# A change to a kernel

A Trainium2 kernel in raw Bass for eight cores. Each change is traced through the code before it is run; then its result is given, and at the end why.

## The inputs

From the reference program:

~~~python
kernel_name = 'mk_seq_postln_d1_jaxref_4096_abcd1f'
def setup_inputs(seed: int = 0):
    np.random.seed(seed)
    _w = jnp.asarray
    def _L0_attn_setup():
        import jax, jax.numpy as jnp
        import numpy as np
        B, T, D = (1, 2048, 4096)
        H, G = (32, 8)
        HD = D // H
        REP = H // G
        KV_DIM = 2 * HD * G
        key = jax.random.key(seed)
        k0, k1, k2, k3 = jax.random.split(key, 4)
        x = jax.random.normal(k0, (B, T, D), dtype=jnp.float32)
        Wq = jax.random.normal(k1, (D, D), dtype=jnp.float32) * 0.02
        Wkv = jax.random.normal(k2, (D, KV_DIM), dtype=jnp.float32) * 0.02
        Wo = jax.random.normal(k3, (D, D), dtype=jnp.float32) * 0.02
        bo = jnp.zeros((D,), dtype=jnp.float32)
        return {'x': x, 'Wq': Wq, 'Wkv': Wkv, 'Wo': Wo, 'bo': bo}
    _L0_attn_in = _L0_attn_setup()
    def _L0_ffn_setup():
        import jax, jax.numpy as jnp
        import numpy as np
        B_, S, D_IN, D_OUT = (4, 2048, 4096, 4096)
        N, RANK, ALPHA = (8, 16, 32)
        SCALE = ALPHA / RANK
        key = jax.random.key(seed)
        kx, ka, kb, kw, kbias = jax.random.split(key, 5)
        x = jax.random.normal(kx, (B_, S, D_IN), dtype=jnp.float32)
        lora_A = jax.random.normal(ka, (N, RANK, D_IN), dtype=jnp.float32) * (1.0 / np.sqrt(D_IN))
        lora_B = jax.random.normal(kb, (N, D_OUT, RANK), dtype=jnp.float32) * (1.0 / np.sqrt(RANK))
        W = jax.random.normal(kw, (D_OUT, D_IN), dtype=jnp.float32) * (1.0 / np.sqrt(D_IN))
        bias = jax.random.normal(kbias, (D_OUT,), dtype=jnp.float32) * 0.01
        lora_weights = jnp.full((N,), 1.0 / N, dtype=jnp.float32)
        return {'x': x, 'lora_A': lora_A, 'lora_B': lora_B, 'W': W, 'bias': bias, 'lora_weights': lora_weights}
    _L0_ffn_in = _L0_ffn_setup()
    _d = {
        "L0_attn_x": _L0_attn_in["x"],
        "L0_attn_Wq": _L0_attn_in["Wq"],
        "L0_attn_Wkv": _L0_attn_in["Wkv"],
        "L0_attn_Wo": _L0_attn_in["Wo"],
        "L0_attn_bo": _L0_attn_in["bo"],
        "L0_ffn_lora_A": _L0_ffn_in["lora_A"],
        "L0_ffn_lora_B": _L0_ffn_in["lora_B"],
        "L0_ffn_W": _L0_ffn_in["W"],
        "L0_ffn_bias": _L0_ffn_in["bias"],
        "L0_ffn_lora_weights": _L0_ffn_in["lora_weights"],
    }
    _x0 = _d["L0_attn_x"]
    _d["L0_attn_x"] = jax.random.normal(jax.random.fold_in(jax.random.key(seed), 1), (4, 2048, 4096), dtype=_x0.dtype)
    del _x0
    return _d
~~~

## The kernel

This version passes the check below.

~~~python
import numpy as np
from contextlib import ExitStack
import concourse.bass as bass
import concourse.mybir as mybir
from concourse.bass_utils import run_bass_kernel_spmd
F32 = mybir.dt.float32
BF16 = mybir.dt.bfloat16
U8 = mybir.dt.uint8
AF = mybir.ActivationFunctionType
ALU = mybir.AluOpType
D = 4096
DC = 32
B = 4
T = 2048
TOK = 1024
H = 32
QTS = 8
NXT = 32
XW = 256
NB = 8
FW = 512
SM_SCALE = 1.0 / float(np.sqrt(128.0))
EPS = 1e-5
MASK_NEG = -1.0e30
LORA_SCALE = 2.0
SCRATCH = 4096
ARENA_BYTES = 223232
OFF_KV = 0
OFF_XM = 65536
OFF_WQ = 131072
OFF_CTX0 = 147456
OFF_S_BIG = (155648, 163840)
OFF_S_SMALL = 172032
OFF_P_BIG = (176128, 180224)
OFF_P_SMALL = (184320, 186368)
OFF_PT_BIG = (188416, 196608)
OFF_PT_SMALL = (203776, 206848)
OFF_MASK = 210944
OFF_SMALL = 212992
OFF_Q = (215040, 219136)
OFF_WKV = 147456
OFF_XT = (65536, 81920, 98304, 114688, 180224, 196608)
OFF_WB = (65536, 98304)
OFF_XCH = (131072, 133120, 135168, 137216)
OFF_BBC = (139264, 141312)
OFF_RST = (143360, 145408)
OFF_ROW = (155648, 172032)
OFF_YROW = (188416, 196608)
OFF_LBT32 = 155648
OFF_HB = 204800
OFF_LAT = 57344
OFF_LBTB = 215040
_CACHED = {}
TILE_ORDER = ([(t, e, jj) for t in range(3) for e in range(2) for jj in range(4)]
              + [(3, 1, jj) for jj in range(4)] + [(3, 0, jj) for jj in range(4)])
FIRST_TILES = (7, 0, 6, 1, 5, 2, 4, 3)
def x_slot(i):
    return (i + 2) % 6
def x_turn(i):
    return sum(1 for k in range(i) if x_slot(k) == x_slot(i))
def task_tile(n):
    return FIRST_TILES[n] if n < 8 else n % 8
def build_nc():
    nc = bass.Bass("TRN2", target_bir_lowering=False, dynamic_dma_scratch_size=SCRATCH)
    d_xs = nc.dram_tensor("xs", [NXT, 128, DC, XW], F32, kind="ExternalInput").ap()
    d_xo = nc.dram_tensor("xo", [QTS, NB, 128, FW], F32, kind="ExternalInput").ap()
    d_wq = nc.dram_tensor("wq", [H, 128, DC, 128], F32, kind="ExternalInput").ap()
    d_wo = nc.dram_tensor("wo", [NB, 128, DC, FW], F32, kind="ExternalInput").ap()
    d_wt = nc.dram_tensor("wt", [NB, 128, DC, FW], F32, kind="ExternalInput").ap()
    d_wkv = nc.dram_tensor("wkv", [128, DC, 512], F32, kind="ExternalInput").ap()
    d_lat = nc.dram_tensor("lat", [128, DC, 128], F32, kind="ExternalInput").ap()
    d_lbt = nc.dram_tensor("lbt", [128, D], F32, kind="ExternalInput").ap()
    d_lw = nc.dram_tensor("lw", [128, 1], F32, kind="ExternalInput").ap()
    d_bo = nc.dram_tensor("bo", [NB, FW], F32, kind="ExternalInput").ap()
    d_bi = nc.dram_tensor("bi", [NB, FW], F32, kind="ExternalInput").ap()
    d_mask = nc.dram_tensor("mask", [128, 384], F32, kind="ExternalInput").ap()
    d_out = nc.dram_tensor("out", [QTS, 128, D], F32, kind="ExternalOutput").ap()
    d_r1 = nc.dram_tensor("r1sc", [QTS, NB, 128, FW], F32, kind="Internal").ap()
    d_r2 = nc.dram_tensor("r2sc", [QTS, NB, 128, FW], F32, kind="Internal").ap()
    arena = nc.alloc_sbuf_tensor("arena", [128, ARENA_BYTES], U8).ap()
    def vbf(off, cols):
        return arena[:, off:off + 2 * cols].bitcast(BF16)
    def vf32(off, cols):
        return arena[:, off:off + 4 * cols].bitcast(F32)
    kv = vbf(OFF_KV, 32768).rearrange("p (g t w c) -> p g t w c", g=2, t=4, w=2)
    wkv = vbf(OFF_WKV, DC * 512)
    xt = [vbf(o, DC * XW) for o in OFF_XT]
    xm = vbf(OFF_XM, 4 * DC * XW).rearrange("p (s k c) -> p s k c", s=4, k=DC)
    wq = [vbf(OFF_WQ + 8192 * s, DC * 128) for s in range(2)]
    s_big = [vf32(o, 2048) for o in OFF_S_BIG]
    s_small = vf32(OFF_S_SMALL, 1024)
    p_big = [vbf(o, 2048) for o in OFF_P_BIG]
    p_small = [vbf(o, 1024) for o in OFF_P_SMALL]
    pt_big = [vbf(OFF_PT_BIG[0], 16 * 256), vbf(OFF_PT_BIG[1], 14 * 256)]
    pt_small = [vbf(OFF_PT_SMALL[0], 6 * 256), vbf(OFF_PT_SMALL[1], 8 * 256)]
    mask = vbf(OFF_MASK, 384)
    qb = [[vbf(OFF_Q[s] + 2048 * i, TOK) for i in range(2)] for s in range(2)]
    ctx0 = vbf(OFF_CTX0, 4 * TOK).rearrange("p (k c) -> p k c", k=4)
    ctxr = vbf(OFF_KV, 28 * TOK).rearrange("p (k c) -> p k c", k=28)
    def ctx(k):
        return ctx0[:, k, :] if k < 4 else ctxr[:, k - 4, :]
    wb = [vbf(o, DC * FW) for o in OFF_WB]
    xch = [vf32(o, FW) for o in OFF_XCH]
    bbc = [vf32(o, FW) for o in OFF_BBC]
    rst = [vf32(o, FW) for o in OFF_RST]
    row = [vf32(o, D) for o in OFF_ROW]
    yrow = [vbf(o, D) for o in OFF_YROW]
    lbt32 = vf32(OFF_LBT32, D)
    hb = vbf(OFF_HB, TOK)
    lat = vbf(OFF_LAT, DC * 128)
    lbtb = vbf(OFF_LBTB, D)
    small = vf32(OFF_SMALL, 512)
    bn = small[:, 0:384].rearrange("p (i b s) -> p i b s", i=QTS, b=NB)
    eps = small[:, 384:385]
    lw = small[:, 385:386]
    mv = small[:, 386:402].rearrange("p (i s) -> p i s", i=QTS)
    sd = small[:, 402:410]
    rstd = small[:, 410:418]
    nmr = small[:, 418:426]
    mx = small[:, 426:434]
    mx1 = small[:, 434:438]
    ls = small[:, 438:446]
    li = small[:, 446:454]
    with ExitStack() as es:
        P = [es.enter_context(nc.psum_tensor(f"P{i}", [128, 1024], F32))[:] for i in range(4)]
        names = (
            [f"x{i}" for i in range(6)] + [f"x0p{i}" for i in range(4)] + [f"wkv{i}" for i in range(4)]
            + ["wq0", "wq1", "mask", "ini", "lat", "lbt", "bbc0", "bbc1"]
            + [f"tr{i}" for i in range(4)]
            + [f"wb{s}{i}" for s in range(2) for i in range(4)]
            + [f"xch{i}" for i in range(4)] + ["rst0", "rst1", "row0", "row1", "r1c0", "r1c1", "yt0", "yt1", "out0", "out1"]
            + ["t_kv", "t_q", "t_s", "t_pv", "t_g", "t_h",
               "a_kv", "a_q", "a_exp", "a_ctx", "a_h", "a_sd", "a_y",
               "v_ini", "v_kv", "v_s", "v_l", "v_p", "v_xb", "v_r", "v_bn", "v_mv", "v_rs", "v_nm", "v_y", "v_lb"]
        )
        S = {n: es.enter_context(nc.semaphore(n)) for n in names}
        def kv_acc(i, a):
            return P[(i % 2) * 2 + a // 2][:, (a % 2) * 512:(a % 2) * 512 + 256]
        def s_ps(n):
            return P[n % 2]
        def q_ps(n):
            return P[2][:, (n % 2) * 512:(n % 2) * 512 + 512]
        PV_BIG = P[3][:, 0:256]
        PV_SMALL = P[3][:, 512:768]
        def step_tiles(d):
            return 7 - d % 4, d % 4
        def pieces(d):
            sb, ss = step_tiles(d)
            big, sml = (2 * sb + 2) * 128, (2 * ss + 2) * 128
            return [(0, sb, 0, 1024, 1), (0, ss, 0, sml, 0), (0, sb, 1024, big - 1024, 1),
                    (1, sb, 0, 1024, 3), (1, ss, 0, sml, 2), (1, sb, 1024, big - 1024, 3)]
        def q_task(n):
            p, r = n // 4, n % 4
            if p == 15:
                return 2 * p + r % 2, r // 2
            return 2 * p + r // 2, r % 2
        def pool_program(g):
            for c in range(4):
                g.dma_start(out=wkv.rearrange("p (k w) -> p k w", k=DC)[:, 8 * c:8 * c + 8, :],
                            in_=d_wkv[:, 8 * c:8 * c + 8, :]).then_inc(S["wkv%d" % c], 16)
                g.dma_start(out=xt[x_slot(0)].rearrange("p (k w) -> p k w", k=DC)[:, 8 * c:8 * c + 8, :],
                            in_=d_xs[0][:, 8 * c:8 * c + 8, :]).then_inc(S["x0p%d" % c], 16)
            for i in range(1, NXT):
                if i >= 6:
                    g.wait_ge(S["t_kv"], 4 * (i - 6) + 4)
                g.dma_start(out=xt[x_slot(i)].rearrange("p (k w) -> p k w", k=DC),
                            in_=d_xs[i]).then_inc(S["x%d" % x_slot(i)], 16)
                if i >= 26 and i < 28:
                    g.dma_start(out=wq[i - 26].rearrange("p (k w) -> p k w", k=DC),
                                in_=d_wq[i - 26]).then_inc(S["wq%d" % (i - 26)], 16)
            g.wait_ge(S["t_kv"], 4 * NXT)
            g.dma_start(out=mask, in_=d_mask).then_inc(S["mask"], 16)
            for h in range(2, H):
                g.wait_ge(S["t_q"], 2 * (h - 2) + 2)
                g.dma_start(out=wq[h % 2].rearrange("p (k w) -> p k w", k=DC),
                            in_=d_wq[h]).then_inc(S["wq%d" % (h % 2)], 16)
            for b in range(2 * NB):
                src = d_wo[b] if b < NB else d_wt[b - NB]
                dst = wb[b % 2].rearrange("p (k w) -> p k w", k=DC)
                if b == 0:
                    g.wait_ge(S["t_q"], 62)
                elif b == 1:
                    g.wait_ge(S["t_q"], 64)
                else:
                    g.wait_ge(S["t_g"], 8 * (b - 1))
                for c in range(4):
                    g.dma_start(out=dst[:, 8 * c:8 * c + 8, :],
                                in_=src[:, 8 * c:8 * c + 8, :]).then_inc(S["wb%d%d" % (b % 2, c)], 16)
                if b == 2:
                    g.wait_ge(S["t_pv"], 128)
                    g.dma_start(out=lat.rearrange("p (k w) -> p k w", k=DC), in_=d_lat).then_inc(S["lat"], 16)
        def pe_program(t):
            for i in range(NXT):
                x = xt[x_slot(i)]
                if i == 0:
                    for c in range(4):
                        t.wait_ge(S["wkv%d" % c], 16)
                        t.wait_ge(S["x0p%d" % c], 16)
                        for a in range(4):
                            for kc in range(8 * c, 8 * c + 8):
                                if a < 2:
                                    mm = t.matmul(kv_acc(i, a), wkv[:, kc * 512 + a * 128:kc * 512 + a * 128 + 128],
                                                  x[:, kc * XW:(kc + 1) * XW], start=(kc == 0), stop=(kc == DC - 1))
                                else:
                                    mm = t.matmul(kv_acc(i, a), x[:, kc * XW + (a - 2) * 128:kc * XW + (a - 1) * 128],
                                                  wkv[:, kc * 512 + 256:kc * 512 + 512], start=(kc == 0), stop=(kc == DC - 1))
                            if c == 3:
                                mm.then_inc(S["t_kv"], 1)
                    continue
                t.wait_ge(S["x%d" % x_slot(i)], 16 * (x_turn(i) + (0 if x_slot(i) == x_slot(0) else 1)))
                for a in range(4):
                    if i >= 2 and a < 2:
                        t.wait_ge(S["a_kv"], 2 * (i - 2) + a + 1)
                    if i >= 2 and a >= 2:
                        t.wait_ge(S["v_kv"], 2 * (i - 2) + a - 1)
                    for kc in range(DC):
                        if a < 2:
                            mm = t.matmul(kv_acc(i, a), wkv[:, kc * 512 + a * 128:kc * 512 + a * 128 + 128],
                                          x[:, kc * XW:(kc + 1) * XW], start=(kc == 0), stop=(kc == DC - 1))
                        else:
                            mm = t.matmul(kv_acc(i, a), x[:, kc * XW + (a - 2) * 128:kc * XW + (a - 1) * 128],
                                          wkv[:, kc * 512 + 256:kc * 512 + 512], start=(kc == 0), stop=(kc == DC - 1))
                    mm.then_inc(S["t_kv"], 1)
            def q_products():
                for n in range(64):
                    h, hf = q_task(n)
                    t.wait_ge(S["wq%d" % (h % 2)], 16 * (h // 2 + 1))
                    if n < 2:
                        t.wait_ge(S["a_kv"], 2 * NXT)
                        t.wait_ge(S["v_kv"], 2 * NXT)
                    else:
                        t.wait_ge(S["a_q"], n - 1)
                    out = q_ps(n).rearrange("p (s c) -> p s c", s=2)
                    for kc in range(DC):
                        mm = t.matmul(out, wq[h % 2][:, kc * 128:(kc + 1) * 128], xm[:, 2 * hf:2 * hf + 2, kc, :],
                                      start=(kc == 0), stop=(kc == DC - 1))
                        if kc == DC - 1:
                            mm.then_inc(S["t_q"], 1)
                        yield
            def g_products(n, k0, k1):
                b, i = n // 8, task_tile(n)
                out = q_ps(n)
                if k0 == 0:
                    if n < 2:
                        t.wait_ge(S["a_q"], 64)
                    else:
                        t.wait_ge(S["v_r"], n - 1)
                for kc in range(k0, k1):
                    if n % 8 == 0 and kc % 8 == 0:
                        t.wait_ge(S["wb%d%d" % (b % 2, kc // 8)], 16 * (b // 2 + 1))
                    if n < 8 and kc == 30:
                        t.wait_ge(S["a_ctx"], 2 * (60 + min(i, 7 - i)) + (1 if i >= 4 else 2))
                    if b == NB and kc == 0:
                        t.wait_ge(S["yt%d" % (i % 2)], 32 * (i // 2 + 1))
                    last = kc == DC - 1 and b < NB
                    mm = t.matmul(out, ctx(kc)[:, i * 128:(i + 1) * 128], wb[b % 2][:, kc * FW:(kc + 1) * FW],
                                  start=(kc == 0), stop=last)
                    if last:
                        mm.then_inc(S["t_g"], 1)
                    yield
                if b >= NB:
                    if n == 8 * NB:
                        t.wait_ge(S["v_lb"], 1)
                        t.wait_ge(S["a_h"], 1)
                    if n == 8 * NB + 4:
                        t.wait_ge(S["a_h"], 2)
                    t.matmul(out, hb[:, i * 128:(i + 1) * 128], lbtb[:, (b - NB) * FW:(b - NB + 1) * FW],
                             start=False, stop=True).then_inc(S["t_g"], 1)
                    yield
            def some(products, n):
                for _ in range(n):
                    next(products)
            def pv(d, small_one):
                p = d // 4
                g = p // 2
                sb, ss = step_tiles(d)
                if small_one:
                    tile, out, pt = ss, PV_SMALL, pt_small[d % 2]
                    t.wait_ge(S["tr0"], 16 * (d + 1))
                    t.wait_ge(S["tr2"], 16 * (d + 1))
                    if d >= 1:
                        t.wait_ge(S["a_ctx"], 2 * (d - 1) + 2)
                else:
                    tile, out, pt = sb, PV_BIG, pt_big[d % 2]
                    t.wait_ge(S["tr1"], 16 * (d + 1))
                    t.wait_ge(S["tr3"], 16 * (d + 1))
                    if d >= 1:
                        t.wait_ge(S["a_ctx"], 2 * (d - 1) + 1)
                for kc in range(2 * tile + 2):
                    mm = t.matmul(out, kv[:, g // 4, g % 4, 1, kc * 128:(kc + 1) * 128], pt[:, kc * 256:(kc + 1) * 256],
                                  start=(kc == 0), stop=(kc == 2 * tile + 1))
                mm.then_inc(S["t_pv"], 1)
            def scores(d, c):
                hh, tile, k0, nk, _ = pieces(d)[c]
                n = 6 * d + c
                p = d // 4
                g = p // 2
                if n < 2:
                    t.wait_ge(S["a_kv"], 2 * NXT)
                    t.wait_ge(S["v_kv"], 2 * NXT)
                else:
                    t.wait_ge(S["v_s"], n - 1)
                if d % 4 == 0 and c == 0:
                    t.wait_ge(S["a_q"], 4 * p + 4)
                for w0 in range(0, nk, 512):
                    w1 = min(nk, w0 + 512)
                    masked = c % 3 != 0 and w1 == nk
                    mm = t.matmul(s_ps(n)[:, w0:w1], qb[p % 2][hh][:, tile * 128:(tile + 1) * 128],
                                  kv[:, g // 4, g % 4, 0, k0 + w0:k0 + w1], start=True, stop=not masked)
                if c % 3 != 0:
                    if n == 1:
                        t.wait_ge(S["mask"], 16)
                    mm = t.matmul(s_ps(n)[:, nk - 256:nk], mask[:, 256:384], mask[:, 0:256], start=False, stop=True)
                mm.then_inc(S["t_s"], 1)
            q = q_products()
            some(q, 128)
            early = [g_products(0, 0, 30), g_products(1, 0, 30), g_products(0, 30, 32), g_products(1, 30, 32)]
            for d in range(64):
                for c in range(6):
                    scores(d, c)
                    if d < 60:
                        some(q, (4, 4, 6, 6, 4, 8)[c])
                    elif d < 62:
                        some(early[d - 60], 5)
                    elif d == 62 and c >= 4:
                        some(early[c - 2], 2)
                    if d >= 2 and c < 2:
                        pv(d - 2, c == 1)
            pv(62, False)
            pv(62, True)
            for n in range(2, 4):
                some(g_products(n, 0, 32), 32)
            pv(63, False)
            pv(63, True)
            for n in range(4, 64):
                some(g_products(n, 0, 32), 32)
            for n in range(64, 128):
                if n in (64, 68):
                    hf = (n - 64) // 4
                    t.wait_ge(S["lat"], 16)
                    t.wait_ge(S["yt0"], 32 * (2 + 2 * hf))
                    t.wait_ge(S["yt1"], 32 * (2 + 2 * hf))
                    for kc in range(DC):
                        mm = t.matmul(P[0][:, hf * 512:hf * 512 + 512], lat[:, kc * 128:(kc + 1) * 128],
                                      ctx(kc)[:, hf * 512:hf * 512 + 512], start=(kc == 0), stop=(kc == DC - 1))
                    mm.then_inc(S["t_h"], 1)
                some(g_products(n, 0, 32), 33)
        def act_program(sc):
            for i in range(NXT):
                t, e, jj = TILE_ORDER[i]
                for a in range(2):
                    sc.wait_ge(S["t_kv"], 4 * i + a + 1)
                    dst = kv[:, a, t, 0, :].rearrange("p (k c) -> p k c", k=16)[:, 4 * jj + e:4 * jj + e + 3:2, :]
                    sc.copy(dst, kv_acc(i, a).rearrange("p (u c) -> p u c", u=2)).then_inc(S["a_kv"], 1)
            def q_out(n):
                h, hf = q_task(n)
                p = h // 2
                sc.wait_ge(S["t_q"], n + 1)
                if n % 4 == 0 and p >= 2:
                    sc.wait_ge(S["t_s"], 24 * (p - 1))
                sc.copy(qb[p % 2][h % 2][:, hf * 512:hf * 512 + 512], q_ps(n)).then_inc(S["a_q"], 1)
            def ctx_out(d, small_one):
                p = d // 4
                sb, ss = step_tiles(d)
                tile, src = (ss, PV_SMALL) if small_one else (sb, PV_BIG)
                sc.wait_ge(S["t_pv"], 2 * d + (2 if small_one else 1))
                k = 2 * p
                both = ctx0[:, k:k + 2, :] if k < 4 else ctxr[:, k - 4:k - 2, :]
                sc.copy(both[:, :, tile * 128:(tile + 1) * 128],
                        src.rearrange("p (u c) -> p u c", u=2)).then_inc(S["a_ctx"], 1)
            def exp_row(d, cls):
                sb, ss = step_tiles(d)
                hh = cls // 2
                last_piece = (1, 2, 4, 5)[cls]
                n = (2 * ss + 2) * 128 if cls % 2 == 0 else (2 * sb + 2) * 128
                src = s_small if cls % 2 == 0 else s_big[hh]
                dst = p_small[hh] if cls % 2 == 0 else p_big[hh]
                col = (d % 2) * 4 + cls
                sc.wait_ge(S["v_s"], 6 * d + last_piece + 1)
                if d >= 1:
                    sc.wait_ge(S["tr%d" % cls], 16 * d)
                sc.activation(dst[:, 0:n], src[:, 0:n], AF.Exp, bias=mx[:, col:col + 1], scale=-1.0,
                              accum_out=ls[:, col:col + 1]).then_inc(S["a_exp"], 1)
            for n in range(4):
                q_out(n)
            for d in range(64):
                if d >= 2:
                    ctx_out(d - 2, False)
                exp_row(d, 0)
                if d >= 2:
                    ctx_out(d - 2, True)
                exp_row(d, 1)
                exp_row(d, 2)
                exp_row(d, 3)
                if d < 60:
                    q_out(4 + d)
            for d in (62, 63):
                ctx_out(d, False)
                ctx_out(d, True)
            for i in range(QTS):
                sc.wait_ge(S["v_mv"], i + 1)
                sc.activation(sd[:, i:i + 1], mv[:, i, 1:2], AF.Sqrt, bias=eps, scale=1.0).then_inc(S["a_sd"], 1)
                sc.wait_ge(S["v_nm"], i + 1)
                if i >= 2:
                    sc.wait_ge(S["yt%d" % (i % 2)], 32 * (i // 2))
                sc.activation(yrow[i % 2][:, 2048:4096], row[i % 2][:, 2048:4096], AF.Identity,
                              bias=nmr[:, i:i + 1], scale=rstd[:, i:i + 1]).then_inc(S["a_y"], 1)
            for hf in range(2):
                sc.wait_ge(S["t_h"], hf + 1)
                sc.copy(hb[:, hf * 512:hf * 512 + 512], P[0][:, hf * 512:hf * 512 + 512]).then_inc(S["a_h"], 1)
            for i in range(QTS):
                sc.wait_ge(S["v_mv"], QTS + i + 1)
                sc.activation(sd[:, i:i + 1], mv[:, i, 1:2], AF.Sqrt, bias=eps, scale=1.0).then_inc(S["a_sd"], 1)
                sc.wait_ge(S["v_nm"], QTS + i + 1)
                sc.activation(row[i % 2][:, 2048:4096], row[i % 2][:, 2048:4096], AF.Identity,
                              bias=nmr[:, i:i + 1], scale=rstd[:, i:i + 1]).then_inc(S["a_y"], 1)
        def dve_program(v):
            v.memset(eps, EPS).then_inc(S["v_ini"], 1)
            for i in range(NXT):
                t, e, jj = TILE_ORDER[i]
                for u in range(2):
                    kc = 2 * (2 * jj + u) + e
                    v.wait_ge(S["t_kv"], 4 * i + 2 + u + 1)
                    v.tensor_copy(kv[:, :, t, 1, kc * 128:(kc + 1) * 128],
                                  kv_acc(i, 2 + u).rearrange("p (g c) -> p g c", g=2)).then_inc(S["v_kv"], 1)
            def shifted(d, c):
                hh, tile, k0, nk, cls = pieces(d)[c]
                n = 6 * d + c
                col = (d % 2) * 4 + cls
                v.wait_ge(S["t_s"], n + 1)
                if cls == 0 and d >= 1:
                    v.wait_ge(S["a_exp"], 4 * (d - 1) + 3)
                if cls == 2:
                    v.wait_ge(S["a_exp"], 4 * d + 1)
                if cls % 2 == 1 and k0 == 0 and d >= 1:
                    v.wait_ge(S["a_exp"], 4 * (d - 1) + cls + 1)
                if cls % 2 == 1 and k0 == 0:
                    v.tensor_scalar(s_big[hh][:, 0:1024], s_ps(n)[:, 0:1024], -SM_SCALE, None, ALU.mult, ALU.min,
                                    accum_out=mx1[:, cls:cls + 1]).then_inc(S["v_s"], 1)
                elif cls % 2 == 1:
                    v.wait_ge(S["v_s"], n - 1)
                    v.tensor_scalar(s_big[hh][:, 1024:1024 + nk], s_ps(n)[:, 0:nk], -SM_SCALE, mx1[:, cls:cls + 1],
                                    ALU.mult, ALU.min, accum_out=mx[:, col:col + 1]).then_inc(S["v_s"], 1)
                else:
                    v.tensor_scalar(s_small[:, 0:nk], s_ps(n)[:, 0:nk], -SM_SCALE, None, ALU.mult, ALU.min,
                                    accum_out=mx[:, col:col + 1]).then_inc(S["v_s"], 1)
            def inverse(d, cls):
                col = (d % 2) * 4 + cls
                v.wait_ge(S["a_exp"], 4 * d + cls + 1)
                v.reciprocal(li[:, col:col + 1], ls[:, col:col + 1]).then_inc(S["v_l"], 1)
            def normed(d, cls):
                sb, ss = step_tiles(d)
                hh = cls // 2
                n = (2 * ss + 2) * 128 if cls % 2 == 0 else (2 * sb + 2) * 128
                p = p_small[hh] if cls % 2 == 0 else p_big[hh]
                col = (d % 2) * 4 + cls
                v.wait_ge(S["v_l"], 4 * d + cls + 1)
                v.tensor_scalar_mul(p[:, 0:n], p[:, 0:n], li[:, col:col + 1]).then_inc(S["v_p"], 1)
            for d in range(64):
                shifted(d, 0)
                if d >= 1:
                    inverse(d - 1, 2)
                shifted(d, 1)
                if d >= 1:
                    normed(d - 1, 2)
                    inverse(d - 1, 3)
                shifted(d, 2)
                if d >= 1:
                    normed(d - 1, 3)
                inverse(d, 0)
                shifted(d, 3)
                normed(d, 0)
                if d == 63:
                    g_out(v, 0)
                shifted(d, 4)
                inverse(d, 1)
                shifted(d, 5)
                normed(d, 1)
                if d == 63:
                    g_out(v, 1)
            inverse(63, 2)
            normed(63, 2)
            inverse(63, 3)
            normed(63, 3)
            for n in range(2, 128):
                if n == 16:
                    v.wait_ge(S["lbt"], 16)
                    v.wait_ge(S["ini"], 16)
                    v.tensor_scalar(lbtb, lbt32, lw, LORA_SCALE, ALU.mult, ALU.mult).then_inc(S["v_lb"], 1)
                g_out(v, n)
                b, i = n // 8, task_tile(n)
                if b % NB == NB - 1:
                    rows_out(v, b // NB, i)
        def g_out(v, n):
            b, i = n // 8, task_tile(n)
            x = xch[n % 4]
            v.wait_ge(S["xch%d" % (n % 4)], 16 * (n // 4 + 1))
            if n % 8 == 0:
                v.wait_ge(S["bbc%d" % (b % 2)], 16 * (b // 2 + 1))
            if b >= NB:
                if n == 8 * NB:
                    v.wait_ge(S["v_rs"], QTS)
                v.tensor_scalar(x, x, mv[:, i, 0:1], rstd[:, i:i + 1],
                                ALU.subtract, ALU.mult).then_inc(S["v_xb"], 1)
                v.wait_ge(S["v_xb"], xb_count(n) - 1)
            v.tensor_tensor(x, x, bbc[b % 2], ALU.add).then_inc(S["v_xb"], 1)
            dst = row[i % 2][:, 3584:4096] if b % NB == NB - 1 else rst[n % 2]
            v.wait_ge(S["t_g"], n + 1)
            if b % NB != NB - 1:
                before = stores_before(n)
                if before:
                    v.wait_ge(S["rst%d" % (n % 2)], 16 * before)
            elif b == NB - 1:
                if i >= 2:
                    v.wait_ge(S["a_y"], i - 1)
                    v.wait_ge(S["r1c%d" % (i % 2)], 16 * (i // 2))
            elif i < 2:
                v.wait_ge(S["a_y"], QTS)
                v.wait_ge(S["r1c%d" % i], 64)
            else:
                v.wait_ge(S["out%d" % (i % 2)], 32 * (i // 2))
            v.wait_ge(S["v_xb"], xb_count(n))
            v.tensor_tensor(dst, q_ps(n), x, ALU.add).then_inc(S["v_r"], 1)
            v.wait_ge(S["v_r"], n + 1)
            v.bn_stats(bn[:, i, b % NB, :], dst).then_inc(S["v_bn"], 1)
        def xb_count(n):
            return n + 1 if n < 64 else 64 + 2 * (n - 63)
        def stores_before(n):
            return sum(1 for k in range(n) if k % 2 == n % 2 and (k // 8) % NB != NB - 1)
        def rows_out(v, ln, i):
            m = QTS * ln + i
            v.wait_ge(S["v_bn"], 64 * ln + 56 + i + 1)
            v.bn_aggr(mv[:, i, :], bn[:, i, :, :]).then_inc(S["v_mv"], 1)
            v.wait_ge(S["a_sd"], m + 1)
            v.reciprocal(rstd[:, i:i + 1], sd[:, i:i + 1]).then_inc(S["v_rs"], 1)
            v.wait_ge(S["v_rs"], m + 1)
            v.wait_ge(S["row%d" % (i % 2)], 16 * (4 * ln + i // 2 + 1))
            v.scalar_tensor_tensor(nmr[:, i:i + 1], mv[:, i, 0:1], -1.0, rstd[:, i:i + 1],
                                   ALU.mult, ALU.mult).then_inc(S["v_nm"], 1)
            dst = row[i % 2] if ln else yrow[i % 2]
            if not ln and i >= 2:
                v.wait_ge(S["yt%d" % (i % 2)], 32 * (i // 2))
            v.tensor_scalar(dst[:, 0:2048], row[i % 2][:, 0:2048], mv[:, i, 0:1], rstd[:, i:i + 1],
                            ALU.subtract, ALU.mult).then_inc(S["v_y"], 1)
        def sp_program(sy):
            sy.dma_start(out=lw, in_=d_lw).then_inc(S["ini"], 16)
            def turned(d, cls):
                sb, ss = step_tiles(d)
                hh = cls // 2
                tile = ss if cls % 2 == 0 else sb
                nk = 2 * tile + 2
                src = p_small[hh] if cls % 2 == 0 else p_big[hh]
                dst = pt_small[d % 2] if cls % 2 == 0 else pt_big[d % 2]
                sy.wait_ge(S["v_p"], 4 * d + cls + 1)
                if d >= 2:
                    sy.wait_ge(S["t_pv"], 2 * (d - 2) + (2 if cls % 2 == 0 else 1))
                out = dst[:, 0:nk * 256].rearrange("p (k u c) -> p k u c", u=2, c=128)[:, :, hh, :]
                sy.dma_start_transpose(out=out, in_=src[:, 0:nk * 128]).then_inc(S["tr%d" % cls], 16)
            def residual(n):
                b, i = n // 8, task_tile(n)
                if n == 0:
                    sy.wait_ge(S["t_q"], 64)
                if n == 64:
                    sy.wait_ge(S["rst0"], 16 * 28)
                    sy.wait_ge(S["rst1"], 16 * 28)
                if n == 120:
                    sy.wait_ge(S["r1c0"], 64)
                    sy.wait_ge(S["r1c1"], 64)
                src = d_xo[i, b] if b < NB else d_r1[i, b - NB]
                sy.dma_start(out=xch[n % 4], in_=src).then_inc(S["xch%d" % (n % 4)], 16)
            def bias(b):
                src = d_bo[b:b + 1, :] if b < NB else d_bi[b - NB:b - NB + 1, :]
                sy.dma_start(out=bbc[b % 2], in_=src.broadcast_to([128, FW])).then_inc(S["bbc%d" % (b % 2)], 16)
            def row_in(ln, i):
                src = d_r2 if ln else d_r1
                sy.dma_start(out=row[i % 2][:, 0:3584].rearrange("p (b c) -> p b c", b=7),
                             in_=src[i, 0:7].rearrange("b p c -> p b c")).then_inc(S["row%d" % (i % 2)], 16)
            for d in range(64):
                if d == 60:
                    for n in range(4):
                        residual(n)
                    bias(0)
                    bias(1)
                for cls in range(4):
                    turned(d, cls)
            sy.wait_ge(S["a_exp"], 256)
            sy.dma_start(out=lbt32, in_=d_lbt).then_inc(S["lbt"], 16)
            for n in range(128):
                b, i = n // 8, task_tile(n)
                ln = b // NB
                sy.wait_ge(S["v_r"], n + 1)
                if b % NB != NB - 1:
                    sy.dma_start(out=(d_r2 if ln else d_r1)[i, b % NB], in_=rst[n % 2]).then_inc(S["rst%d" % (n % 2)], 16)
                elif b == NB - 1:
                    sy.dma_start(out=d_r1[i, b], in_=row[i % 2][:, 3584:4096]).then_inc(S["r1c%d" % (i % 2)], 16)
                if n + 4 < 128:
                    residual(n + 4)
                if n % 8 == 7 and b + 2 < 2 * NB:
                    bias(b + 2)
                if n == 55 or n == 119:
                    sy.wait_ge(S["rst0"], 16 * 28 * (1 + ln))
                    sy.wait_ge(S["rst1"], 16 * 28 * (1 + ln))
                    if ln == 0:
                        sy.wait_ge(S["v_lb"], 1)
                        sy.wait_ge(S["t_pv"], 128)
                    else:
                        sy.wait_ge(S["a_y"], QTS)
                        sy.wait_ge(S["v_y"], QTS)
                    row_in(ln, 0)
                    row_in(ln, 1)
                if b % NB == NB - 1:
                    m = QTS * ln + i
                    sy.wait_ge(S["v_y"], m + 1)
                    if ln == 0:
                        sy.wait_ge(S["a_y"], m + 1)
                        sy.dma_start_transpose(out=ctx0[:, :, i * 128:(i + 1) * 128],
                                               in_=yrow[i % 2][:, 0:512]).then_inc(S["yt%d" % (i % 2)], 16)
                        sy.dma_start_transpose(out=ctxr[:, :, i * 128:(i + 1) * 128],
                                               in_=yrow[i % 2][:, 512:4096]).then_inc(S["yt%d" % (i % 2)], 16)
                    else:
                        sy.dma_start(out=d_out[i][:, 0:2048], in_=row[i % 2][:, 0:2048]).then_inc(S["out%d" % (i % 2)], 16)
                        sy.wait_ge(S["a_y"], m + 1)
                        sy.dma_start(out=d_out[i][:, 2048:4096], in_=row[i % 2][:, 2048:4096]).then_inc(S["out%d" % (i % 2)], 16)
                        if i + 2 < QTS:
                            sy.wait_ge(S["out%d" % (i % 2)], 32 * (i // 2 + 1))
                    if i + 2 < QTS:
                        row_in(ln, i + 2)
            sy.wait_ge(S["out0"], 128)
            sy.wait_ge(S["out1"], 128)
        with nc.Block() as block:
            @block.gpsimd
            def _(g):
                pool_program(g)
            @block.sync
            def _(sy):
                sp_program(sy)
            @block.tensor
            def _(t):
                pe_program(t)
            @block.vector
            def _(v):
                dve_program(v)
            @block.scalar
            def _(sc):
                act_program(sc)
    return nc
def _stage_inputs(L0_attn_x, L0_attn_Wq, L0_attn_Wkv, L0_attn_Wo, L0_attn_bo,
                  L0_ffn_lora_A, L0_ffn_lora_B, L0_ffn_W, L0_ffn_bias,
                  L0_ffn_lora_weights):
    f32 = np.float32
    x = np.asarray(L0_attn_x, f32)
    Wq = np.asarray(L0_attn_Wq, f32)
    Wkv = np.asarray(L0_attn_Wkv, f32)
    Wo = np.asarray(L0_attn_Wo, f32)
    bo = np.asarray(L0_attn_bo, f32)
    lA = np.asarray(L0_ffn_lora_A, f32)
    lB = np.asarray(L0_ffn_lora_B, f32)
    W = np.asarray(L0_ffn_W, f32)
    bi = np.asarray(L0_ffn_bias, f32)
    lw = np.asarray(L0_ffn_lora_weights, f32)
    wt = np.ascontiguousarray(W.T.reshape(DC, 128, NB, FW).transpose(2, 1, 0, 3))
    lat = np.ascontiguousarray(lA.reshape(128, D).T.reshape(DC, 128, 128).transpose(1, 0, 2))
    lbt = np.ascontiguousarray(lB.transpose(0, 2, 1).reshape(128, D))
    lwr = np.ascontiguousarray(np.repeat(lw, 16).reshape(128, 1))
    bo_r = np.ascontiguousarray(bo.reshape(NB, FW))
    bi_r = np.ascontiguousarray(bi.reshape(NB, FW))
    wq_h = Wq.reshape(DC, 128, H, 128).transpose(2, 1, 0, 3)
    wo_h = Wo.reshape(H, 128, D)
    xb = x.reshape(B, 16, 128, DC, 128)
    in_maps = []
    rows_by_core = []
    for c in range(8):
        bq = c // 2
        odd = c % 2
        perm = [b for b in range(B) if b != bq] + [bq]
        order = [gl * 16 + perm[t] * 4 + r for gl in range(2) for t in range(4) for r in range(4)]
        rows = np.concatenate([np.arange(128) + 128 * (2 * s + odd) for s in range(QTS)])
        rows_by_core.append(rows)
        xs = np.empty((NXT, 128, DC, XW), f32)
        for i, (t, e, jj) in enumerate(TILE_ORDER):
            par = odd if e == 0 else 1 - odd
            for u in range(2):
                blk = 2 * (2 * jj + u) + par
                xs[i, :, :, u * 128:(u + 1) * 128] = xb[perm[t], blk].transpose(2, 1, 0)
        if odd == 0:
            wq = np.ascontiguousarray(wq_h[order])
            wo = np.ascontiguousarray(wo_h[order].reshape(DC, 128, NB, FW).transpose(2, 1, 0, 3))
            cols = np.concatenate([np.arange(128) + 512 * bq + 128 * k for k in (0, 2, 1, 3)])
            wkv = np.ascontiguousarray(Wkv[:, cols].reshape(DC, 128, 512).transpose(1, 0, 2))
        xo = np.ascontiguousarray(x[bq][rows].reshape(QTS, 128, NB, FW).transpose(0, 2, 1, 3))
        mask = np.zeros((128, 384), f32)
        mask[:, 0:128] = np.where(np.arange(128)[None, :] <= np.arange(128)[:, None],
                                    np.float32(0.0), np.float32(MASK_NEG))
        mask[:, 128:256] = 0.0 if odd else MASK_NEG
        mask[:, 256:384] = np.eye(128, dtype=f32)
        in_maps.append({
            "xs": xs, "xo": xo, "wq": wq, "wo": wo, "wt": wt, "wkv": wkv,
            "lat": lat, "lbt": lbt, "lw": lwr, "bo": bo_r, "bi": bi_r, "mask": mask,
        })
    return in_maps, rows_by_core
def kernel(**inputs):
    in_maps, rows_by_core = _stage_inputs(**inputs)
    if "nc" not in _CACHED:
        _CACHED["nc"] = build_nc()
    nc = _CACHED["nc"]
    res = run_bass_kernel_spmd(nc, in_maps, core_ids=list(range(8)))
    out = np.empty((B, T, D), np.float32)
    for c in range(8):
        out[c // 2, rows_by_core[c], :] = np.asarray(res.results[c]["out"]).reshape(TOK, D)
    return out
~~~

## The check

Each version is built for the chip and then run in the instruction-level simulator with its race detector on. The run must end, and the outputs must be finite and agree with the reference within bounds. A version can fail by a data race, a semaphore race, a deadlock, NaN or inf, wrong values, a read of memory that it has not written, or a refusal by the build. The simulator fills memory that was never written with NaN and refuses most reads of bytes that still belong to an earlier tile.

## Change 1, to the kernel above

~~~diff
--- before.py
+++ after.py
@@ -127,7 +127,7 @@
             [f"x{i}" for i in range(6)] + [f"x0p{i}" for i in range(4)] + [f"wkv{i}" for i in range(4)]
             + ["wq0", "wq1", "mask", "ini", "lat", "lbt", "bbc0", "bbc1"]
             + [f"tr{i}" for i in range(4)]
-            + [f"wb{s}{i}" for s in range(2) for i in range(4)]
+            + [f"wb{s}{i}" for s in range(2) for i in range(8)]
             + [f"xch{i}" for i in range(4)] + ["rst0", "rst1", "row0", "row1", "r1c0", "r1c1", "yt0", "yt1", "out0", "out1"]
             + ["t_kv", "t_q", "t_s", "t_pv", "t_g", "t_h",
                "a_kv", "a_q", "a_exp", "a_ctx", "a_h", "a_sd", "a_y",
@@ -154,6 +154,10 @@
             if p == 15:
                 return 2 * p + r % 2, r // 2
             return 2 * p + r // 2, r % 2
+        def wq_piece(g, h, c):
+            dst = wq[h % 2].rearrange("p (k w) -> p k w", k=DC)
+            g.dma_start(out=dst[:, 4 * c:4 * c + 4, :],
+                        in_=d_wq[h][:, 4 * c:4 * c + 4, :]).then_inc(S["wq%d" % (h % 2)], 16)
         def pool_program(g):
             for c in range(4):
                 g.dma_start(out=wkv.rearrange("p (k w) -> p k w", k=DC)[:, 8 * c:8 * c + 8, :],
@@ -166,14 +170,16 @@
                 g.dma_start(out=xt[x_slot(i)].rearrange("p (k w) -> p k w", k=DC),
                             in_=d_xs[i]).then_inc(S["x%d" % x_slot(i)], 16)
                 if i >= 26 and i < 28:
-                    g.dma_start(out=wq[i - 26].rearrange("p (k w) -> p k w", k=DC),
-                                in_=d_wq[i - 26]).then_inc(S["wq%d" % (i - 26)], 16)
+                    for c in range(8):
+                        wq_piece(g, i - 26, c)
             g.wait_ge(S["t_kv"], 4 * NXT)
             g.dma_start(out=mask, in_=d_mask).then_inc(S["mask"], 16)
             for h in range(2, H):
                 g.wait_ge(S["t_q"], 2 * (h - 2) + 2)
-                g.dma_start(out=wq[h % 2].rearrange("p (k w) -> p k w", k=DC),
-                            in_=d_wq[h]).then_inc(S["wq%d" % (h % 2)], 16)
+                for c in range(8):
+                    if h >= 4:
+                        g.wait_ge(S["t_s"], 6 * (2 * h - 6) + c)
+                    wq_piece(g, h, c)
             for b in range(2 * NB):
                 src = d_wo[b] if b < NB else d_wt[b - NB]
                 dst = wb[b % 2].rearrange("p (k w) -> p k w", k=DC)
@@ -183,9 +189,17 @@
                     g.wait_ge(S["t_q"], 64)
                 else:
                     g.wait_ge(S["t_g"], 8 * (b - 1))
-                for c in range(4):
-                    g.dma_start(out=dst[:, 8 * c:8 * c + 8, :],
-                                in_=src[:, 8 * c:8 * c + 8, :]).then_inc(S["wb%d%d" % (b % 2, c)], 16)
+                for c in range(8):
+                    if b == 0:
+                        g.wait_ge(S["t_s"], 6 * 58 + c)
+                        for kc in range(4 * c, 4 * c + 4):
+                            g.dma_start(out=dst[:, kc, :], in_=src[:, kc, :]).then_inc(S["wb0%d" % c], 16)
+                        continue
+                    if b == 1 and c == 0:
+                        for cls in range(4):
+                            g.wait_ge(S["tr%d" % cls], 16 * 64)
+                    g.dma_start(out=dst[:, 4 * c:4 * c + 4, :],
+                                in_=src[:, 4 * c:4 * c + 4, :]).then_inc(S["wb%d%d" % (b % 2, c)], 16)
                 if b == 2:
                     g.wait_ge(S["t_pv"], 128)
                     g.dma_start(out=lat.rearrange("p (k w) -> p k w", k=DC), in_=d_lat).then_inc(S["lat"], 16)
@@ -224,7 +238,7 @@
             def q_products():
                 for n in range(64):
                     h, hf = q_task(n)
-                    t.wait_ge(S["wq%d" % (h % 2)], 16 * (h // 2 + 1))
+                    t.wait_ge(S["wq%d" % (h % 2)], 128 * (h // 2 + 1))
                     if n < 2:
                         t.wait_ge(S["a_kv"], 2 * NXT)
                         t.wait_ge(S["v_kv"], 2 * NXT)
@@ -246,8 +260,8 @@
                     else:
                         t.wait_ge(S["v_r"], n - 1)
                 for kc in range(k0, k1):
-                    if n % 8 == 0 and kc % 8 == 0:
-                        t.wait_ge(S["wb%d%d" % (b % 2, kc // 8)], 16 * (b // 2 + 1))
+                    if n % 8 == 0 and kc % 4 == 0:
+                        t.wait_ge(S["wb%d%d" % (b % 2, kc // 4)], 16 * (b // 2 + 1) + (0 if b % 2 else 48))
                     if n < 8 and kc == 30:
                         t.wait_ge(S["a_ctx"], 2 * (60 + min(i, 7 - i)) + (1 if i >= 4 else 2))
                     if b == NB and kc == 0:
~~~

### Trace

1. The diff, in order.
- Semaphore names: `wb{s}{i}` grows from 4 to 8 per side (`wb00`..`wb17`).
- New helper `wq_piece`: moves 4 of the 32 chunks of a head's `wq` slot, +16 on `wq0` or `wq1`.
- Pool, `i` 26 and 27: eight pieces instead of one DMA.
- Pool, heads 2..31: eight pieces, and from `h >= 4` a wait on `t_s` before each.
- Pool, `wb`: eight chunks of 4. Block 0 splits each into 4 single-`kc` DMAs behind a `t_s` wait; block 1 first waits for all four `tr` semaphores.
- PE: the `wq` wait becomes `128 * (h // 2 + 1)`.
- PE: the `wb` wait comes every 4 `kc`, with +48 for even `b`.

2. Names and operands. The name list had 74 entries and now has 82, below the 256 semaphores on the core, of which some are reserved. `wq_piece` is defined before `pool_program`, inside the scope of `wq` and `S`. A piece has shape [128,4,128] on both sides and `dst[:, kc, :]` is [128,512] on both sides. They cast fp32 to bf16 on the gpsimd queue, where a casting DMA belongs. `4*c:4*c+4` for c = 0..7 covers chunks 0..31. No SBUF is added. Closed.

3. Counts on `wq`. Head 0 gives 8 × 16 = 128 on `wq0`; head 2 brings 256, and head 30 brings 2048 = 128 × 16. The PE waits 128 × (h // 2 + 1), so every head matches. Can increments of head h+2 fill a wait for head h, when eight DMAs share a semaphore and finish in any order? Head h+2 is issued only after `g.wait_ge(S["t_q"], 2 * (h - 2) + 2)`, written for the new head, so both tasks of the old head are complete. Only the full sum of the pieces issued so far can satisfy the wait. The same wait orders the overwrite after the old reads: h = 2 waits for `t_q` 2 (tasks 0 and 1, head 0), and h = 31 waits for 60 (tasks 0..59, heads up to 29). The new `t_s` wait is added to that wait and does not replace it.

4. Can the `t_s` waits deadlock against the PE? `some(q, 128)` does tasks 0..3. After that 4+4+6+6+4+8 = 32 products per d give task 4+d in step d.
- h = 4: tasks 8 and 9, at d = 4 and 5. Pieces wait for `t_s` 12..19, reached by `scores(3, 0)`. `t_q` 6 comes at the end of d = 1. Closed.
- h = 16: pieces wait for 156..163, reached by `scores(27, 0)`; use begins at d = 28. Closed.
- h = 30: task 60 at d = 56; pieces wait for 324..331, reached by `scores(55, 0)`. Closed.
- h = 31: `q_task` reorders p = 15, so task 61 is already head 31, at d = 57, a step earlier than the pattern. Pieces wait for 336..343. Is 343 reached before the PE blocks? `scores(57, 0)` is n = 342, whose increment makes 343, and the loop runs `scores(d, c)` before `some(q, ...)`. So the PE issues that score, then waits at `wq1 >= 2048`, and the last piece can go.

5. Does `scores(57, 0)` itself need head 31? It waits for `v_s` 341, which is `shifted(56, 4)`. That follows scores of d = 56 and exps of d = 55 and 56. ScalarE reaches them past `q_out(59)`, whose task 59 ran at d = 55. No `a_q` wait applies, since 57 % 4 is 1. Nothing there needs task 61, so the tight case closes with no slack to spare in the order but no cycle.

6. Block 0 of `wb`. `wb[0]` covers bytes 65536..98304, the first two slots of `xm`, read by tasks with hf = 0. The last of those are tasks 60 and 61, and `g.wait_ge(S["t_q"], 62)` still stands. Chunks wait for `t_s` 348..355; 355 comes with `scores(59, 0)`. The first reader is `early[0]` in d = 60, so there is no cycle.
Counts: 4 DMAs × 16 = 64 per semaphore, and the PE waits 16 × 1 + 48 = 64. For b = 2 the value is 80 and the wait 16 × 2 + 48 = 80; for b = 14 it is 64 + 7 × 16 = 176 against 16 × 8 + 48 = 176. Odd b: b = 1 gives 16, b = 15 gives 128, equal to 16 × (b // 2 + 1).

7. Is every chunk waited for before reading? With `kc % 4 == 0` at `n % 8 == 0`, product 0 waits at kc = 0, 4, ..., 28. `early[0]` does 30 products, so the kc = 28 wait on `wb07` covers 28..31, including the kc = 30 and 31 that `early[2]` reads later. `early[1]` (n = 1) starts at d = 61, after `early[0]` has waited for all eight. Block 2 writes to the same slot only after `t_g` 8, when n = 0..7 are complete, so no later increment can meet a block 0 wait. Closed.

8. Block 1 waits for `tr0`..`tr3` >= 1024, and 64 transposes of 16 each make exactly 1024. Could those transposes need block 1? `turned(63, 3)` needs `normed(63, 3)`, which on VectorE stands after `g_out(v, 0)` and `g_out(v, 1)`. Those need `t_g` 1 and 2, from `early[2]` and `early[3]` at d = 62, c = 4 and 5, on `wb[0]`. Their `a_ctx` waits are 121 and 122, from step 60, whose `pv` runs at d = 62, c = 0 and 1. `xch` and `bbc` come from the SP block at d = 60, behind `t_q` 64 (task 63, d = 59). The first reader of `wb[1]` is n = 8, after `pv(63, ...)`, which itself waits for the same transposes. No cycle. `t_q` 64 still protects hf = 1 of `xm`.

9. Remaining places. `lat` keeps `t_pv` 128 and its order after block 2; block 2 needs `t_g` 8 from n = 0..7, all on `wb[0]`, and n = 4..7 run after `pv(63, ...)`. First loads of `wq` at i = 26 and 27 go to 131072..147456, below `wkv` at 147456 and above the `xt` slots ending at 131072; nothing read them earlier. Smaller DMAs each carry no more descriptors than the ones they replace, so the 4096-byte scratch is asked for no larger single transfer.

10. Weighing. No race, miscount or cycle was found. The riskiest new access is the last piece of head 31, which waits for `t_s` 343; it closes because `scores(d, c)` is issued before `some(q, ...)` at d = 57, c = 0. What stays open is a limit in the builder on values such as 2048 or on queue depth, on which the Trainium skill does not say. The forecast is a pass.

Verdict before the run: it passes the check (chance of passing: 88 in 100).

### Result

The version passed the check. It also gave the right result on a Trainium2 chip.

## Why change 1 passed

A near version deadlocked:

~~~text
DeadlockException: Deadlock detected!
simulate(): machine quiescent with 5 timeline(s) still parked — deadlock:
  Core 0: PL waits for PE, PE waits for PL.
  Core 0: PL is stuck at I-632 (EventSemaphore, just before kernel.py:198): t_s (Sem158) is 364 and must be >= 366. PE I-11148 (Matmult, kernel.py:324) would add 1, but comes 7 instructions after I-11141, where PE is stuck; 19 more instructions would add to it.
  Core 0: PE is stuck at I-11141 (EventSemaphore, just before kernel.py:267): wb04 (Sem130) is 0 and must be >= 16. PL I-633 (DMACopy, kernel.py:198) would add 16, but comes 1 instruction after I-632, where PL is stuck; 7 more instructions would add to it.
[cut]
~~~

From that version to this one:

~~~diff
--- before.py
+++ after.py
@@ -192,5 +192,8 @@
                 for c in range(8):
                     if b == 0:
-                        g.wait_ge(S["t_s"], 6 * 59 + 3 * c)
+                        g.wait_ge(S["t_s"], 6 * 58 + c)
+                        for kc in range(4 * c, 4 * c + 4):
+                            g.dma_start(out=dst[:, kc, :], in_=src[:, kc, :]).then_inc(S["wb0%d" % c], 16)
+                        continue
                     if b == 1 and c == 0:
                         for cls in range(4):
@@ -259,5 +262,5 @@
                 for kc in range(k0, k1):
                     if n % 8 == 0 and kc % 4 == 0:
-                        t.wait_ge(S["wb%d%d" % (b % 2, kc // 4)], 16 * (b // 2 + 1))
+                        t.wait_ge(S["wb%d%d" % (b % 2, kc // 4)], 16 * (b // 2 + 1) + (0 if b % 2 else 48))
                     if n < 8 and kc == 30:
                         t.wait_ge(S["a_ctx"], 2 * (60 + min(i, 7 - i)) + (1 if i >= 4 else 2))
~~~

Easiest to break: Pool's `t_s` waits must be met before the PE stops on the chunk they guard. The code fixes this by the PE's program order. For block 0, `g.wait_ge(S["t_s"], 6 * 58 + c)` asks for 348 to 355. `scores(59, 0)` is n = 354 and brings 355. The first reader, `early[0]`, starts at d = 60 after `scores(60, 0)` has brought 361, so no reader stands before its own trigger.

The near version had `6 * 59 + 3 * c`. For c = 4 that is 366, which needs n = 365, `scores(60, 5)`. But `early[0]` takes five products per step, and kc = 16 comes in the fourth step, after `scores(60, 3)` (n = 363) has brought `t_s` to 364. The message shows this pair: Pool at I-632 with `t_s` 364 against 366, PE at I-11141 with `wb04` 0 against 16.

Splitting block 0 by `kc` also changes the count: four DMAs of 16 give 64, and `(0 if b % 2 else 48)` raises the wait to match, 80 at b = 2 and 176 at b = 14.

Head 31's last piece is tighter: 343 arrives with `scores(57, 0)`, issued just before the PE waits for `wq1` at 2048.

The trace in hindsight. The forecast was right. Step 6 decided the place where the near version broke: 355 arrives with `scores(59, 0)` and the first reader is in d = 60. Step 4 closed the tightest wait, 343 at d = 57, by issue order.

Step 9 is false in "above the `xt` slots ending at 131072" if read as all six: only four lie below 131072, and the other two occupy 180224 to 212992. The conclusion stands, since neither touches 131072 to 147456. The other numbers recount correctly, among them 74 and 82 names, 2048, 176, 1024, and 121 and 122.

The doubt left in step 10 about a limit on values such as 2048 or on queue depth is settled for this kernel by the check and the chip run.

To carry over. When loads are paced by a progress semaphore of the engine that consumes them, compute for each chunk the largest value waited for and the value reached when the consumer first stops on that chunk. The former must not exceed the latter, at reordered heads and early starts too.
